# A change to a kernel

A Trainium2 kernel in raw Bass. Each change is traced through the code before it is run; then its result is given, and at the end why.

## The inputs

The reference program's inputs, by name, type and shape:

~~~text
x: float32 [12500, 128]
src: int32 [212500]
dst: int32 [212500]
edge_type_8: int32 [212500]
L0_gnn_W1_in: float32 [256, 128]
L0_gnn_b1_in: float32 [128]
L0_gnn_W2_in: float32 [128, 128]
L0_gnn_b2_in: float32 [128]
L0_gnn_W1_hid: float32 [256, 128]
L0_gnn_b1_hid: float32 [128]
L0_gnn_W2_hid: float32 [128, 128]
L0_gnn_b2_hid: float32 [128]
L0_gnn_W1_out: float32 [256, 128]
L0_gnn_b1_out: float32 [128]
L0_gnn_W2_out: float32 [128, 128]
L0_gnn_b2_out: float32 [128]
L1_gnn_weights: float32 [8, 128, 128]
~~~

## The kernel

This version passes the check below. Parts that the changes do not touch are left out, as marked.

~~~python
from contextlib import ExitStack
import numpy as np
import concourse.bass as bass
from concourse import mybir
from concourse.alu_op_type import AluOpType as ALU
F32 = mybir.dt.float32
I32 = mybir.dt.int32
BF16 = mybir.dt.bfloat16
ACT = mybir.ActivationFunctionType
AX_X = mybir.AxisListType.X
PE_ENGINE = mybir.EngineType.PE
DVE_ENGINE = mybir.EngineType.DVE
P = 128
# ... lines 14 to 19 left out
CB = 7
# ... lines 21 to 24 left out
def gnn_kernel(nc, x, src, dst, etype, params, w_rel, out):
# ... lines 26 to 35 left out
    NQ = -(-NT // P)
    NTP = NQ * P
# ... lines 38 to 40 left out
    NC = NB // CB
    NBT = NB + 1
# ... lines 43 to 55 left out
    row_dst = nc.dram_tensor("row_dst", (NTP, P), BF16).ap()
    row_cut = nc.dram_tensor("row_cut", (NTP, P), BF16).ap()
    col_src = nc.dram_tensor("col_src", (P, NTP), I32).ap()
    col_end = nc.dram_tensor("col_end", (P, NTP), F32).ap()
# ... lines 60 to 65 left out
    blk_row = nc.dram_tensor("blk_row", (NQ, P), I32).ap()
    tab_b = nc.dram_tensor("tab_b", (NB * P, P), F32).ap()
    with ExitStack() as ctx:
        def sb(name, shape, dt=F32):
            return ctx.enter_context(nc.sbuf_tensor(name, shape, dt))
        def sem(name):
            return ctx.enter_context(nc.semaphore(name))
        ps = ctx.enter_context(nc.psum_tensor("ps", [P, 8, 512], F32))
        flat = ps[:, :, :].rearrange("p b c -> p (b c)")
        agg = sb("agg", [P, NBT * P])
        tab_a = sb("tab_a", [P, NBT * 3 * P], BF16)
        blocks = sb("blocks", [1, NTP], I32)
        ident = sb("ident", [P, P])
# ... lines 79 to 87 left out
        b1row = sb("b1row", [P, 3, P])
# ... lines 89 to 101 left out
            def cut(self, n, dt=F32, parts=P):
                words = n if dt != BF16 else n // 2
                ap = self.base[0:parts, self.at:self.at + words]
                self.at += words
                assert self.at <= self.size, self.at
                return ap if dt == F32 else ap.bitcast(dt)
# ... lines 108 to 132 left out
        blk_i = a.cut(NQ, I32)
# ... lines 134 to 148 left out
        loc_b = [a.cut(P, BF16) for _ in range(2)]
        cut_b = [a.cut(P, BF16) for _ in range(2)]
        src_o = [a.cut(P, I32) for _ in range(2)]
# ... lines 152 to 154 left out
        afull = [a.cut(CB * P) for _ in range(2)]
# ... lines 156 to 164 left out
        end_o = [a.cut(P) for _ in range(2)]
# ... lines 166 to 231 left out
        assert a.at <= RUNS * NBT
# ... lines 233 to 246 left out
        acc = a.cut(NBT * P)
        zout = [a.cut(R * P) for _ in range(CB - 1)]
        zout.append(work[:, WORK - R * P:WORK])
        xt = afull
        a = Area(work, WORK)
        got = [a.cut(GT * P).rearrange("p (t f) -> p t f", f=P) for _ in range(LG)]
        off_r = [a.cut(GT * P).rearrange("p (t n) -> p t n", n=P) for _ in range(2)]
        hot_r = [a.cut(GT * P).rearrange("p (t n) -> p t n", n=P) for _ in range(4)]
# ... lines 255 to 267 stand in the diff
        s_last = sem("s_last")
        s_row0 = sem("s_row0")
        s_gp = sem("s_gp")
        s_pv = sem("s_pv")
        s_pt = sem("s_pt")
        s_blk = sem("s_blk")
# ... lines 274 to 278 left out
        s_store = [sem(f"s_store{k}") for k in range(2)]
        s_xin = [sem(f"s_xin{k}") for k in range(2)]
        s_xt = sem("s_xt")
        s_xc = sem("s_xc")
        s_xs = sem("s_xs")
        s_ta = sem("s_ta")
        s_tb = sem("s_tb")
        s_af = sem("s_af")
        s_hi = sem("s_hi")
        s_re = sem("s_re")
        s_mid = sem("s_mid")
        s_lo = sem("s_lo")
# ... lines 291 to 347 left out
        s_acc0 = sem("s_acc0")
# ... lines 349 to 355 left out
        s_fy = sem("s_fy")
        s_fd = sem("s_fd")
# ... lines 358 to 364 stand in the diff
        PV_FULL = PV_CONST + 2
        PV_WIN0 = PV_FULL + 2
        PV_START = PV_WIN0 + 4
        PV_TILES = PV_START + 4
        PV_PAST = PV_TILES + 4
        PV_BLK = PV_PAST + 6
# ... lines 371 to 375 left out
        def stage_rows():
            pairs_at = [("pair", k, j) for k in range(1, 11) for j in reversed(range(k))]
            table = pairs_at + [("sign", 11, 0)] + [("up", 11, j) for j in reversed(range(11))]
            for k in range(12, 19):
                table += [("turn", k, 0)] + [("up", k, b) for b in reversed(range(k - 11))]
                table += [("turn", k, 1)] + [("up", k, j) for j in reversed(range(11))]
            return table
        STAGES = stage_rows()
        TURNS = [u for u, row in enumerate(STAGES) if row[0] == "turn"]
# ... lines 385 to 399 left out
        assert SORT_END + 2 < NL
        def plain_before(u):
            return sum(1 for row in STAGES[:u] if row[0] != "turn")
# ... lines 403 to 415 left out
        def loop(eng, first, end):
            return nc.Fori(first, end, engines=[eng.engine], hint_back_edge=True)
        def after(eng, semaphore, value):
            if not (isinstance(value, int) and value <= 0):
                eng.wait_ge(semaphore, value)
        def blocked(ap):
            return ap.rearrange("p (b f) -> p b f", f=P)
        def part_view(c, h):
            return tab_a[:, bass.ds(c * (CB * 3 * P), CB * 3 * P)].rearrange(
                "p (b t f) -> p b t f", t=3, f=P)[:, :, h, :]
        def chunk_of(ap, c):
            return ap[:, bass.ds(c * CB * P, CB * P)]
# ... lines 428 to 431 left out
        def _(sp):
            tick = lambda: sp.sem_inc(s_tick["sp"], 1)
# ... lines 434 to 439 left out
            with nc.allow_non_contiguous_dma(reason="the last edge of each row of 128, once"):
# ... lines 441 to 444 left out
            for l in range(3):
# ... lines 446 to 448 left out
                sp.dma_start(b1row[:, l], as_row(b1).to_broadcast([P, P])).then_inc(s_w, 16)
                with nc.allow_non_contiguous_dma(reason="a bias as a column, once"):
                    sp.dma_start(b2col[:, l:l + 1], b2.rearrange("(n a) -> n a", a=1)).then_inc(s_w, 16)
# ... lines 452 to 472 stand in the diff
                tick()
                if whole:
                    sp.dma_start(xin[s], x[bass.ds(c * CB * P, CB * P), :].rearrange("(b p) f -> p b f", p=P)
                                 ).then_inc(s_xin[s], 16)
                else:
                    c0 = (NC - 1) * CB * P
                    sp.dma_start(xin[s][:, 0:CB - 1, :],
                                 x[c0:c0 + (CB - 1) * P, :].rearrange("(b p) f -> p b f", p=P)
                                 ).then_inc(s_xin[s], 16)
                    sp.dma_start(xin[s][0:LAST, CB - 1, :], x[c0 + (CB - 1) * P:N, :]).then_inc(s_xin[s], 16)
            def store_b(l, i, s):
                c = 2 * i + s
                sp.wait_ge(s_bf, l * NC + c + 2)
                tick()
                sp.dma_start(tab_b[bass.ds(c * CB * P, CB * P), :].rearrange("(b p) f -> p b f", p=P),
                             bout[s].rearrange("p (b f) -> p b f", f=P)).then_inc(s_bd[s], 16)
            for l in range(3):
# ... lines 490 to 505 stand in the diff
                            store_b(l, i, s)
                sp.wait_ge(s_lo, NC * (l + 1) + 2)
                if l == 0:
                    for s in range(2):
                        sp.wait_ge(s_store[s], 64 * (NQ // 2))
                    sp.wait_ge(s_neg, 1)
                sp.dma_start(scan_rows[SENT:SENT + 1, :], b2neg[:, l * P:(l + 1) * P]).then_inc(s_sent, 16)
                def load_two(i, k):
                    at = Lt(l, i, k)
                    for c, of in enumerate((row_dst, row_cut)):
                        sp.dma_start(two[k][:, c, :], of[bass.ds(at.g * GT, GT), :].rearrange("t e -> (t e)")
                                     .partition_broadcast(P)).then_inc(s_two[k], 16)
                def store_body(i, following):
                    for k in range(LG):
# ... lines 520 to 522 left out
                        sp.dma_start(scan_rows[bass.ds(at.g * GT * P, GT * P), :].rearrange("(p t) f -> p t f", t=GT),
# ... lines 524 to 532 left out
                else:
                    sp.wait_ge(s_tb, NC * (l + 1) + 2)
# ... lines 535 to 552 left out
                def store_blocks():
                    sp.wait_ge(s_rk, RK_BLK)
                    tick()
                    with nc.allow_non_contiguous_dma(reason="the tiles' blocks, once"):
# ... lines 557 to 563 left out
                if l == 0:
                    with loop(sp, 0, NL - 1) as i:
                        store_body(i, i + 1)
                elif l == 1:
                    with loop(sp, 0, SORT_END + 1) as i:
                        store_body(i, i + 1)
                    store_key()
                    with loop(sp, SORT_END + 1, NL - 1) as i:
# ... lines 572 to 574 left out
                else:
                    with loop(sp, 0, 8) as i:
                        store_body(i, i + 1)
                    store_pairs()
                    with loop(sp, 8, WIN_BODY) as i:
                        store_body(i, i + 1)
                    store_blocks()
                    with loop(sp, WIN_BODY, WIN_BODY + 3) as i:
                        store_body(i, i + 1)
                    for n in range(NQ // 2):
                        store_rel(n)
                        with loop(sp, WIN_BODY + 3 + 2 * n, WIN_BODY + 5 + 2 * n) as i:
                            store_body(i, i + 1)
                    with loop(sp, WIN_BODY + 3 + NQ, NL - 1) as i:
                        store_body(i, i + 1)
                store_body(NL - 1, 0 if l < 2 else None)
            def root_x(i, s, whole=True):
# ... lines 592 to 594 left out
                if whole:
                    sp.dma_start(xres[s], x[bass.ds(c * CB * P, CB * P), :].rearrange("(b p) f -> p b f", p=P)
# ... lines 597 to 603 left out
            def store_z(blk, j, count):
# ... lines 605 to 607 left out
                sp.dma_start(z_tab[bass.ds(blk * (P * R), P * R), :].rearrange("(p r) f -> p (r f)", r=R), zout[j]
# ... lines 609 to 616 left out
            with loop(sp, 0, NC // 2 - 2) as i:
# ... lines 618 to 621 left out
            root_x(NC // 2 - 1, 1, whole=False)
# ... lines 623 to 625 left out
            sp.dma_start(blocks[:, :], blk_row2.rearrange("q p -> (q p)").rearrange("(a n) -> a n", a=1)
# ... lines 627 to 631 left out
            def load_rel(i, k):
                at = Lt(0, i, k)
                sp.dma_start(meta[k], col_rel[:, bass.ds(at.g * (4 * GT), 4 * GT)]).then_inc(s_cr[k], 16)
            for k in range(LG):
                load_rel(0, k)
            with loop(sp, 0, NL - 1) as i:
# ... lines 638 to 642 left out
            def store_out(c, s):
                sp.wait_ge(s_fo, c + 1)
                tick()
                if isinstance(c, int) and c == NC - 1:
                    sp.dma_start(out[c * CB * P:c * CB * P + (CB - 1) * P, :].rearrange("(b p) f -> p b f", p=P),
                                 blocked(y_out[s][:, 0:(CB - 1) * P])).then_inc(s_out[s], 16)
                    sp.dma_start(out[(NB - 1) * P:N, :], y_out[s][0:LAST, (CB - 1) * P:CB * P]).then_inc(s_out[s], 16)
                else:
# ... lines 651 to 659 stand in the diff
            tick = lambda: pool.sem_inc(s_tick["pool"], 1)
            g.memset(pad_vals[:, 0:TAIL], NO_BLOCK).then_inc(s_gp, 1)
            exact = dict(allow_small_or_imprecise_dtypes=True)
# ... lines 663 to 670 left out
            as_elements = lambda v: v.rearrange("(a n) -> a n", a=1)
            pool.wait_ge(s_padd, 3 * 16)
            pool.wait_ge(s_pv, PV_WIN0)
            g.indirect_dma_start(win_i, None, as_elements(dst_pad),
                                 bass.IndirectOffsetOnAxis(ap=win_at, axis=1)).then_inc(s_row0, 16)
            pool.wait_ge(s_pad, 2 * 16)
            with loop(pool, 0, NQ // 2) as i:
                pool.wait_ge(s_from, i + 1)
                tick()
                for s in range(2):
                    for to, of in ((dst_w[s], dst_pad), (src_w[s], src_pad)):
# ... lines 682 to 692 stand in the diff
                else:
                    pool.wait_ge(s_res, c + 1)
                for b, rows_at in enumerate(ends_of(c)):
                    g.indirect_dma_start(xin[s][:, b, :], None, scan_rows,
# ... lines 697 to 707 stand in the diff
                    pool.wait_ge(s_bd[s], 8 * NC * (l + 1))
                if l == 0:
                    pool.wait_ge(s_lo, NC + 2)
                    g.iota(row_base, [[GT * P, NTP // GT], [1, GT]], base=1 - GT, channel_multiplier=0, **exact
                           ).then_inc(s_base, 1)
                def gather_body(i):
                    for k in range(LG):
# ... lines 715 to 719 left out
                        for t in range(GT):
                            g.indirect_dma_start(rows[k][:, t, :], None, tab_b,
                                                 bass.IndirectOffsetOnAxis(
                                                     ap=idx[at.h][:, at.j * GT + t:at.j * GT + t + 1], axis=0)
                                                 ).then_inc(s_rows[k], 16)
                def key_windows():
                    pool.wait_ge(s_rk, RK_WIN)
                    tick()
                    g.indirect_dma_start(win2_i, None, key_s.rearrange("(a n) -> a n", a=1),
                                         bass.IndirectOffsetOnAxis(ap=at2, axis=1)).then_inc(s_kwin, 16)
                def pair_windows(n):
# ... lines 731 to 733 left out
                    for s in range(2):
                        g.indirect_dma_start(win2[s].rearrange("p e f -> p (e f)"), None,
                                             pairs.rearrange("n f -> (n f)").rearrange("(a n) -> a n", a=1),
                                             bass.IndirectOffsetOnAxis(ap=from2[s], axis=1)).then_inc(s_win2[s], 16)
                if l < 2:
                    with loop(pool, 0, NL) as i:
                        gather_body(i)
                else:
                    with loop(pool, 0, 9) as i:
                        gather_body(i)
                    key_windows()
                    with loop(pool, 9, WIN_BODY) as i:
                        gather_body(i)
                    for n in range(NQ // 2):
                        pair_windows(n)
                        with loop(pool, WIN_BODY + 2 * n, WIN_BODY + 2 * n + 2) as i:
                            gather_body(i)
                    with loop(pool, WIN_BODY + NQ, NL) as i:
# ... lines 752 to 766 left out
            with loop(pool, 0, NL) as i:
                for k in range(LG):
# ... lines 769 to 772 left out
                    for t in range(GT):
                        g.indirect_dma_start(got[k][:, t, :], None, z_tab,
                                             bass.IndirectOffsetOnAxis(ap=meta_i[k][:, t:t + 1], axis=0)
                                             ).then_inc(s_got[k], 16)
# ... lines 777 to 782 stand in the diff
            last.then_inc(s_pt, 1)
            pe.wait_ge(s_pv, PV_START)
            mm(ps[0:NB, 1, 0:1], step_mat[0:NBT, 0:NB], start, start=True, stop=True).then_inc(s_pt, 1)
            pe.wait_ge(s_pv, PV_TILES)
            mm(ps[0:NB, 2, 0:1], upto_mat[0:NB, 0:NB], nt_f, start=True, stop=True).then_inc(s_pt, 1)
            pe.wait_ge(s_pv, PV_PAST)
            for q in range(NQ):
                last = mm(ps[:, 3, 2 * q:2 * q + 2], past[:, q * P:(q + 1) * P], shift2, start=True, stop=True)
            last.then_inc(s_pt, 1)
            pe.wait_ge(s_w, NW * 16)
# ... lines 793 to 803 stand in the diff
                pe.wait_ge(s_xs, cc + 1)
                pe.wait_ge(s_af, cc + 1)
                for b in range(CB):
                    last = mm(flat[:, b * P:(b + 1) * P], xs[s][:, b * P:(b + 1) * P], wd[:, l], start=True, stop=True)
                last.then_inc(s_ta, 1)
                if turn:
                    turn_x(*turn)
                pe.wait_ge(s_bf, cc + 1)
                for b in range(CB):
                    last = mm(flat[:, 1024 + b * P:1024 + (b + 1) * P], xs[s][:, b * P:(b + 1) * P], w1[:, l, 1],
                              start=True, stop=True)
                last.then_inc(s_tb, 1)
            def turn_x(l, i, s, extra=0):
# ... lines 817 to 820 left out
                for b in range(CB):
                    last = tr(flat[:, 3072 + b * P:3072 + (b + 1) * P], xin[s][:, b, :], ident[:, :])
                last.then_inc(s_xt, 1)
            def step(l, i, k, lo=False, hi=False):
                live = lambda d: not ((lo and k < d) or (hi and k >= d))
                if live(0):
                    at = Lt(l, i, k)
                    _, blk = nc.values_load_multi_w_load_instructions(
                        blocks[0:1, bass.ds(at.g * GT, GT)], engines=[PE_ENGINE], min_val=0, max_val=NB,
# ... lines 830 to 833 left out
                    for t in range(GT):
                        to = ps[:, at.s, t * P:(t + 1) * P]
                        mm(to, rows[at.k][:, t, :], ident[:, :], is_transpose=True, start=True, stop=False)
                        for h in range(3):
                            last = mm(to, tab_a[:, bass.ds(blk[t] * (3 * P) + h * P, P)],
# ... lines 839 to 853 left out
                if live(2):
# ... lines 855 to 857 left out
                    for t in range(GT):
                        last = tr(ps[:, 4 + at.s, t * P:(t + 1) * P], scan[at.s][:, t * P:(t + 1) * P], ident[:, :])
                    last.then_inc(s_p3, 1)
            def end_rows():
                pe.wait_ge(s_ec, 3)
                for q in range(NQ):
                    last = tr(flat[:, q * P:(q + 1) * P], end_at[:, q * P:(q + 1) * P], ident[:, :])
# ... lines 865 to 870 left out
            def turn_keys(n, r):
# ... lines 872 to 876 left out
                for t in range(4):
                    last = tr(ps[:, 6 + r % 2, t * P:(t + 1) * P], sort_b[u % 2][:, (4 * r + t) * P:(4 * r + t + 1) * P],
                              ident[:, :])
                last.then_inc(s_stp, 1)
            def rank_products(i, k):
                if (i, k) == (3, 0):
                    pe.wait_ge(s_rk, RK_ENDS)
                    for f in range(4):
                        last = tr(ps[0:1, 6, f * P:(f + 1) * P], tail_c[:, f:f + 1], ident[:, :])
                elif (i, k) == (4, 0):
                    pe.wait_ge(s_rk, RK_ROWS)
                    tr(ps[:, 7, 0:1], ahead[:, 0:P], ident[0:1, 0:1])
                    last = tr(ps[:, 7, 1:2], back[:, 1:P + 1], ident[0:1, 0:1])
# ... lines 890 to 906 left out
            def turn_windows(n):
                pe.wait_ge(s_wv2, 4 * n + 4)
                for s in range(2):
# ... lines 910 to 926 stand in the diff
                pe.wait_ge(s_lo, NC * (l + 1) + 2)
                for k in range(LG):
                    step(l, 0, k, lo=True)
                def plain_bodies(first, end):
                    if first < end:
                        with loop(pe, first, end) as i:
# ... lines 933 to 966 left out
            def turn_root(i, s):
                c = 2 * i + s
                pe.wait_ge(s_af, 3 * NC + c + 2)
                pe.wait_ge(s_x1c, c + 1)
                for b in range(CB):
                    last = tr(flat[:, 2048 + s * 1024 + b * P:2048 + s * 1024 + (b + 1) * P],
                              agg[:, bass.ds((c * CB + b) * P, P)], ident[:, :])
                last.then_inc(s_x1t, 1)
            wr_cols = wr_t[:, :, :].rearrange("p r j -> p (r j)")
            def relate(i, s, j):
# ... lines 977 to 983 left out
                mm(flat[:, to:to + 512], by, wr_cols[:, 0:512], start=True, stop=True)
                mm(flat[:, to + 512:to + 1024], by, wr_cols[:, 512:1024], start=True, stop=True).then_inc(s_zp, 1)
# ... lines 986 to 990 left out
            pe.sem_inc(s_x1c, 2)
# ... lines 992 to 994 left out
            pe.sem_inc(s_pr, LG)
            with loop(pe, 0, NL) as i:
# ... lines 997 to 1006 left out
        def _(act):
            tick = lambda: act.sem_inc(s_tick["act"], 1)
            a_ = nc.scalar.activation
            def copy_chunk(l, i, s):
                c = 2 * i + s
                act.wait_ge(s_xt, l * NC + c + 3)
                act.wait_ge(s_tb, l * NC + c + 1)
                tick()
                if l == 0:
                    a_(xs[s], flat[:, 3072:3072 + CB * P], ACT.Copy).then_inc(s_xs, 1)
                else:
                    a_(xs[s], flat[:, 3072:3072 + CB * P], ACT.Relu, bias=b2col[:, l - 1:l]).then_inc(s_xc, 1)
            def b_chunk(l, i, s):
                cc = l * NC + 2 * i + s
                act.wait_ge(s_tb, cc + 3)
                after(act, s_bd[s], 16 * (l * (NC // 2) + i))
                tick()
                a_(bout[s], flat[:, 1024:1024 + CB * P], ACT.Copy).then_inc(s_bf, 1)
            def high_part(l, i, s):
                c = 2 * i + s
                act.wait_ge(s_af, l * NC + c + 2)
                tick()
                a_(part_view(c, 0), blocked(afull[s]), ACT.Copy).then_inc(s_hi, 1)
            def mid_part(l, i, s):
# ... lines 1031 to 1033 left out
                a_(part_view(c, 1), blocked(afull[s]), ACT.Copy).then_inc(s_mid, 1)
# ... lines 1035 to 1038 left out
            def scale_chunk(i, s):
# ... lines 1040 to 1042 left out
                for b in range(CB):
                    last = a_(agg[:, bass.ds((c * CB + b) * P, P)], resid[s][:, b * P:(b + 1) * P], ACT.Identity,
                              scale=inv_dev[s][:, b:b + 1], bias=off_dev[s][:, b:b + 1])
                last.then_inc(s_af, 1)
            def copy_root(i, s):
# ... lines 1048 to 1050 left out
                a_(xt[s], flat[:, 2048 + s * 1024:2048 + s * 1024 + CB * P], ACT.Copy).then_inc(s_x1c, 1)
            def evict_z(i, s, j):
# ... lines 1053 to 1057 left out
                a_(zout[j][:, 0:512], flat[:, to:to + 512], ACT.Copy).then_inc(s_za, 1)
# ... lines 1059 to 1076 left out
            def chunks(l):
# ... lines 1078 to 1080 left out
                with loop(act, 1, NC // 2 - 1) as i:
# ... lines 1082 to 1087 left out
            def load_idx(l, i, h, ends=False):
                act.dma_start(idx[h], col_src[:, bass.ds((i * 2 + h) * HT, HT)]).then_inc(s_idx[h], 16)
                if ends:
                    act.dma_start(end_c[h], col_end[:, bass.ds((i * 2 + h) * HT, HT)]).then_inc(s_endc[h], 16)
            def step(l, i, k, lo=False, hi=False, following=None, wrap=False):
# ... lines 1093 to 1103 left out
                if live(2):
                    at = Lt(l, i, k, 2)
                    act.wait_ge(s_p3, at.G + 3)
                    after(act, s_st[at.s], 16 * (HG * at.n + at.k // 2))
                    a_(h2e[at.s], ps[:, 4 + at.s, :], ACT.Copy).then_inc(s_h2e, 1)
            for q in (s_h1, s_h2e):
                act.sem_inc(q, 2)
            act.sem_inc(s_bf, 1)
            for l in range(3):
                if l == 0:
                    act.wait_ge(s_pv, PV_CONST)
                    act.wait_ge(s_w, NW * 16)
                chunks(l)
                act.wait_ge(s_lo, NC * (l + 1) + 2)
                for s in range(2):
                    act.wait_ge(s_bd[s], 8 * NC * (l + 1))
                if l == 0:
                    for s in range(2):
                        act.wait_ge(s_store[s], 64 * (NQ // 2))
# ... lines 1123 to 1126 left out
                with loop(act, 1, NL - 1) as i:
# ... lines 1128 to 1133 left out
                if l == 0:
                    act.wait_ge(s_et, 1)
                    a_(row_t, flat[:, 0:NTP], ACT.Copy).then_inc(s_er, 3)
            act.sem_inc(s_za, 2)
# ... lines 1138 to 1162 left out
            act.sem_inc(s_hr, 2)
            offsets_of(0, 0)
            with loop(act, 0, NL - 1) as i:
# ... lines 1166 to 1175 left out
            def finish_chunk(c, s):
                act.wait_ge(s_fy, c + 1)
                tick()
# ... lines 1179 to 1185 stand in the diff
                              scale=o_inv[s][:, b:b + 1], bias=o_off[s][:, b:b + 1])
                last.then_inc(s_fo, 1)
# ... lines 1188 to 1195 stand in the diff
            tick = lambda: dve.sem_inc(s_tick["dve"], 1)
            done = [0]
            def pv(ins):
                done[0] += 1
                ins.then_inc(s_pv, 1)
                dve.wait_ge(s_pv, done[0])
                return done[0]
            dve.wait_ge(s_gp, GP_ALL)
            pv(v.tensor_scalar(ident[:, :], iota[:, :], pidx[:, 0:1], None, ALU.is_equal))
            pv(v.tensor_scalar(upto_mat, iota[:, :], pidx[:, 0:1], None, ALU.is_ge))
            pv(v.tensor_scalar(starts[0], iota[:, :], 1.0, pidx[:, 0:1], ALU.add, ALU.is_equal))
            pv(v.tensor_tensor(step_mat, starts[0], ident[:, :], ALU.subtract))
# ... lines 1208 to 1213 left out
            assert pv(v.memset(tab_a[:, NB * 3 * P:], 0.0)) == PV_CONST
# ... lines 1215 to 1218 left out
            assert pv(compared) == PV_FULL
            dve.wait_ge(s_pt, 1)
            pv(v.tensor_copy(cnt0, ps[0:NBT, 0, 0:1]))
            assert pv(v.tensor_scalar(win_at, cnt0, float(P), 1.0, ALU.mult, ALU.add)) == PV_WIN0
# ... lines 1223 to 1226 left out
            assert pv(v.scalar_tensor_tensor(out=start, in0=cnt0, scalar=float(P), in1=cnt1,
# ... lines 1228 to 1232 left out
            assert pv(v.tensor_copy(nt_f, nt_i)) == PV_TILES
# ... lines 1234 to 1238 left out
            assert pv(v.tensor_scalar(past, iota_j, upto, None, ALU.is_ge)) == PV_PAST
# ... lines 1240 to 1246 left out
            assert pv(v.tensor_copy(blk_i, blk_f)) == PV_BLK
            dve.wait_ge(s_w, NW * 16)
            for l in range(3):
                pv(v.tensor_tensor(wd[:, l], w1[:, l, 0], w1[:, l, 1], ALU.subtract))
            v.tensor_scalar(b2neg[:, :], b2neg[:, :], -1.0, None, ALU.mult).then_inc(s_neg, 1)
            dve.wait_ge(s_pt, 5)
            pv(v.tensor_copy(wr_t[:, :, :].rearrange("p r j -> p (r j)"), flat[:, 2048:2048 + R * P]))
            def windows(i):
# ... lines 1255 to 1261 stand in the diff
                        for s in range(2):
                            end = part(s)
                    n[0] += 1
                    end.then_inc(s_wv, 1)
                    dve.wait_ge(s_wv, i * WV + n[0])
                    tick()
                for s in range(2):
                    dve.wait_ge(s_win[s], 32 * (i + 1))
                tick()
                stage(
                    lambda s: v.tensor_copy(win_base[s], base_f[:, bass.ds(2 * i + s, 1)]),
                    lambda s: v.tensor_copy(dst_f[s], dst_w[s]),
                    lambda s: v.tensor_copy(src_f[s], src_w[s]))
                if not last:
                    windows(i + 1)
                stage(
                    lambda s: v.tensor_scalar(loc_f[s], dst_f[s][:, 1:P + 1], win_base[s], float(OUT_OF_BLOCK),
# ... lines 1279 to 1284 stand in the diff
                                              ALU.mult, ALU.add))
                for s in range(2):
                    after(dve, s_store[s], 64 * i)
                tick()
                stage(
                    lambda s: v.tensor_tensor(end_f[s], no_end[s], loc_f[s], ALU.max))
                for s in range(2):
                    v.tensor_scalar(cut_b[s], signs[s], BIG, None, ALU.mult)
                    v.tensor_copy(loc_b[s], loc_f[s])
# ... lines 1294 to 1311 stand in the diff
            def guard(l, i, s):
                c = 2 * i + s
# ... lines 1314 to 1319 left out
            def remainder(l, i, s):
                c = 2 * i + s
                dve.wait_ge(s_hi, l * NC + c + 1)
                tick()
                v.tensor_tensor(blocked(afull[s]), blocked(afull[s]), part_view(c, 0), ALU.subtract).then_inc(s_re, 1)
            def low_part(l, i, s):
                c = 2 * i + s
                dve.wait_ge(s_mid, l * NC + c + 1)
# ... lines 1328 to 1340 stand in the diff
                if l > 0 and not (isinstance(cc, int) and cc == l * NC):
                    low_part(l, *((i, 0) if s == 1 else (i - 1, 1)))
            def step(l, i, k, lo=False, hi=False):
# ... lines 1344 to 1358 left out
                if live(2):
# ... lines 1360 to 1365 left out
                    if l == 0 and at.j == HG - 1:
                        dve.wait_ge(s_found, at.G + 3)
                        tick()
                        v.tensor_copy(end_at[:, bass.ds((at.i * 2 + at.h) * HT, HT)], ps[:, 6 + at.h, 0:HT]
# ... lines 1370 to 1412 left out
            def sort_stage(u):
# ... lines 1414 to 1417 left out
                elif STAGES[u - 1][0] == "turn":
# ... lines 1419 to 1437 left out
            def evict_keys(u, r):
# ... lines 1439 to 1442 left out
                if way == 0:
                    v.tensor_tensor(blocked(to), blocked(ps[:, 6 + r % 2, :]),
                                    masks[:, phase - 12:phase - 11, :].to_broadcast([P, 4, P]), ALU.mult
# ... lines 1446 to 1448 left out
            def sort_work(i, k):
                if i == 1 and k < 4:
                    key_work(k)
                for u, when in WHEN.items():
                    if STAGES[u][0] != "turn":
# ... lines 1454 to 1463 left out
            def rank_work(i, k):
# ... lines 1465 to 1531 left out
                elif (i, k) == (6, 4):
                    rk_wait()
                    rk(v.tensor_tensor(step2, step2, ident[:, :], ALU.subtract))
# ... lines 1535 to 1537 left out
                    assert ranked[0] == RK_FULL
                elif (i, k) == (7, 6):
# ... lines 1540 to 1543 left out
                    assert ranked[0] == RK_WIN
                elif (i, k) == (9, 4):
# ... lines 1546 to 1551 left out
                    assert ranked[0] == RK_START
                elif (i, k) == (10, 4):
# ... lines 1554 to 1561 left out
                    assert ranked[0] == RK_TILES
                elif (i, k) == (11, 4):
# ... lines 1564 to 1570 left out
                    assert ranked[0] == RK_PAST
                elif (i, k) == (12, 4):
# ... lines 1573 to 1585 left out
                    assert ranked[0] == RK_BLK
# ... lines 1587 to 1596 left out
            def window_work(n, part):
# ... lines 1598 to 1609 left out
                elif part == 4:
# ... lines 1611 to 1613 left out
                    for s in range(2):
                        v.tensor_scalar(loc2[s], hi_i[s], base2_f[:, 2 * n + s:2 * n + s + 1], float(OUT_OF_BLOCK),
                                        ALU.subtract, ALU.min)
# ... lines 1617 to 1632 left out
                elif part == 10:
                    dve.wait_ge(s_wt2, n + 1)
                    for s in range(2):
                        after(dve, s_crs[s], 16 * n)
                    tick()
                    for s in range(2):
                        per = out2[s].rearrange("p (g f t) -> p f g t", f=4, t=GT)
                        turned = ps[:, 6 + s, :].rearrange("p (f g t) -> p f g t", f=4, t=GT)
                        v.tensor_copy(per[:, 0].bitcast(I32), turned[:, 0])
                        v.tensor_scalar(per[:, 1], turned[:, 1], -1.0, None, ALU.mult)
# ... lines 1643 to 1659 stand in the diff
                    for s in range(2):
                        dve.wait_ge(s_bd[s], 8 * NC)
                    v.memset(end_at, 0.0).then_inc(s_zero, 1)
# ... lines 1663 to 1675 left out
                with loop(dve, alone, NL) as i:
# ... lines 1677 to 1682 left out
            dve.sem_inc(s_res, 2)
            def evict_z(i, s, j):
# ... lines 1685 to 1687 left out
                after(dve, s_zd[j], 16 * (2 * i + s))
                tick()
                v.tensor_copy(zout[j][:, 512:1024], flat[:, to:to + 512]).then_inc(s_zv, 1)
            def norm_chunk(i, s, before=None, last=False):
# ... lines 1692 to 1705 left out
                ch(v.tensor_tensor(xin[s], xin[s], b2row[:, :].unsqueeze(1).to_broadcast([P, CB, P]), ALU.add))
# ... lines 1707 to 1720 left out
                for b in range(CB):
                    end = v.bn_stats(st6[:, b, :], resid[s][:, b * P:(b + 1) * P])
                ch(end)
                evict(4)
                chained()
                for b in range(CB):
                    end = v.bn_aggr(mv[s][:, b, :], st6[:, b, :])
                end.then_inc(s_y, 1)
# ... lines 1729 to 1731 left out
                v.reciprocal(inv_dev[s], dev[s]).then_inc(s_inv, 1)
                dve.wait_ge(s_inv, c + 1)
                tick()
# ... lines 1735 to 1742 stand in the diff
            for c in range(2, NC):
                norm_chunk(c // 2, c % 2, before=(c // 2 - 1, c % 2), last=c == NC - 1)
# ... lines 1745 to 1751 stand in the diff
            dve.sem_inc(s_acc, 3 * GT + 1)
            def rel_step(i, k):
                at = Lt(0, i, k)
                _, blk = nc.values_load_multi_w_load_instructions(
                    blocks[0:1, bass.ds(at.g * GT, GT)], engines=[DVE_ENGINE], min_val=0, max_val=NB,
# ... lines 1757 to 1759 left out
                for t in range(GT):
                    dve.wait_ge(s_acc, GT * at.g + t + 3 * GT + 1)
                    here = acc[:, bass.ds(blk[t] * P, P)]
                    v.tensor_tensor(here, ps[:, k % 4, t * P:(t + 1) * P], here, ALU.add).then_inc(s_acc, 1)
            with loop(dve, 0, NL) as i:
# ... lines 1765 to 1767 left out
            def sums(c, s):
                m = [0]
                def ch(ins):
# ... lines 1771 to 1777 stand in the diff
                    end = v.bn_stats(o_st6[s][:, b, :], y_in[s][:, b * P:(b + 1) * P])
                ch(end)
                for b in range(CB):
                    end = v.bn_aggr(o_mv[s][:, b, :], o_st6[s][:, b, :])
                end.then_inc(s_fy, 1)
            def offsets(c, s):
                dve.wait_ge(s_fd, c + 1)
                v.reciprocal(o_inv[s], o_dev[s]).then_inc(s_fi, 1)
                dve.wait_ge(s_fi, c + 1)
                v.scalar_tensor_tensor(out=o_off[s], in0=o_mv[s][:, :, 0], scalar=-1.0, in1=o_inv[s],
                                       op0=ALU.mult, op1=ALU.mult).then_inc(s_fc, 1)
# ... lines 1789 to 1796 stand in the diff
def kernel(**inputs):
    import numpy as _np
# ... lines 1799 to 1813 left out
~~~

## The check

Each version is built for the chip and then run in the instruction-level simulator with its race detector on. The run must end, and the outputs must be finite and agree with the reference within bounds. A version can fail by a data race, a semaphore race, a deadlock, NaN or inf, wrong values, a read of memory that it has not written, or a refusal by the build. The simulator fills memory that was never written with NaN and refuses most reads of bytes that still belong to an earlier tile. The race detector takes semaphore waits and drains, with what follows from them, as order. Queue order serves between TensorE's matmuls and transposes, except in the row-tile case below; on another engine it does not order a compute instruction's write after an earlier compute instruction's read, whatever the distance. It also counts as data races, when nothing orders them, two engines on one PSUM bank and 32-partition quadrant, reads included; two matmuls from different row tiles of one tiling mode into one bank and quadrant; and two Pool instructions in which different Q7 cores both read or both write the same 16 partitions, the cores being counted from each operand's start partition. A wait on an engine's compute instruction covers its earlier compute instructions. Most reads of SBUF or PSUM bytes last written under another tensor's name are refused, padding included.

## Change 1, to the kernel above

~~~diff
--- before.py
+++ after.py
@@ -255,13 +255,13 @@
         meta = [a.cut(4 * GT) for _ in range(LG)]
         meta_i = [ap.bitcast(I32) for ap in meta]
         a = Area(work, WORK)
-        y_in = [a.cut(CB * P) for _ in range(2)]
-        y_out = [a.cut(CB * P) for _ in range(2)]
-        o_st6 = [a.cut(CB * 6).rearrange("p (b s) -> p b s", s=6) for _ in range(2)]
-        o_mv = [a.cut(CB * 2).rearrange("p (b s) -> p b s", s=2) for _ in range(2)]
-        o_dev = [a.cut(CB) for _ in range(2)]
-        o_inv = [a.cut(CB) for _ in range(2)]
-        o_off = [a.cut(CB) for _ in range(2)]
+        y_in = [a.cut(CB * P) for _ in range(4)]
+        y_out = [a.cut(CB * P) for _ in range(4)]
+        o_st6 = [a.cut(CB * 6).rearrange("p (b s) -> p b s", s=6) for _ in range(4)]
+        o_mv = [a.cut(CB * 2).rearrange("p (b s) -> p b s", s=2) for _ in range(4)]
+        o_dev = [a.cut(CB) for _ in range(4)]
+        o_inv = [a.cut(CB) for _ in range(4)]
+        o_off = [a.cut(CB) for _ in range(4)]
         s_padd = sem("s_padd")
         s_pad = sem("s_pad")
         s_w = sem("s_w")
@@ -358,7 +358,7 @@
         s_fi = sem("s_fi")
         s_fc = sem("s_fc")
         s_fo = sem("s_fo")
-        s_out = [sem(f"s_out{k}") for k in range(2)]
+        s_out = [sem(f"s_out{k}") for k in range(4)]
         GP_PAD, GP_ALL = 3, 9
         SLOTS = LG
         PV_CONST = 11
@@ -452,21 +452,15 @@
                 sp.dma_start(b2neg[:, l * P:(l + 1) * P], as_row(b2)).then_inc(s_w, 16)
             sp.dma_start(b2row[:, :], as_row(params[2][3]).to_broadcast([P, P])).then_inc(s_w, 16)
             sp.dma_start(wr_raw, w_rel.rearrange("r i j -> i r j")).then_inc(s_w, 16)
-            sp.wait_ge(s_pv, PV_BLK)
-            with nc.allow_non_contiguous_dma(reason="the tiles' blocks, once"):
-                sp.dma_start(blk_row.rearrange("q p -> p q"), blk_i).then_inc(s_blk, 16)
-            sp.wait_ge(s_blk, 16)
-            sp.dma_start(blocks[:, :], blk_row.rearrange("q p -> (q p)").rearrange("(a n) -> a n", a=1)
-                         ).then_inc(s_blk, 16)
-            with loop(sp, 0, NQ // 2) as i:
+            def store_edges(i):
                 sp.wait_ge(s_wo, i + 1)
                 tick()
                 for s in range(2):
                     q = 2 * i + s
-                    sp.dma_start(row_dst[bass.ds(q * P, P), :], loc_b[s]).then_inc(s_store[s], 16)
-                    sp.dma_start(row_cut[bass.ds(q * P, P), :], cut_b[s]).then_inc(s_store[s], 16)
-                    sp.dma_start(col_src[:, bass.ds(q * P, P)], src_o[s]).then_inc(s_store[s], 16)
-                    sp.dma_start(col_end[:, bass.ds(q * P, P)], end_o[s]).then_inc(s_store[s], 16)
+                    sp.dma_start(row_dst[q * P:(q + 1) * P, :], loc_b[s]).then_inc(s_store[s], 16)
+                    sp.dma_start(row_cut[q * P:(q + 1) * P, :], cut_b[s]).then_inc(s_store[s], 16)
+                    sp.dma_start(col_src[:, q * P:(q + 1) * P], src_o[s]).then_inc(s_store[s], 16)
+                    sp.dma_start(col_end[:, q * P:(q + 1) * P], end_o[s]).then_inc(s_store[s], 16)
             def x_chunk(i, s, free, whole=True):
                 c = 2 * i + s
                 sp.wait_ge(free, c + 1)
@@ -490,16 +484,19 @@
                 if l == 0:
                     for s in range(2):
                         x_chunk(0, s, s_xt)
-                    with loop(sp, 0, NC // 2 - 2) as i:
+                    sp.wait_ge(s_pv, PV_BLK)
+                    with nc.allow_non_contiguous_dma(reason="the tiles' blocks, once"):
+                        sp.dma_start(blk_row.rearrange("q p -> p q"), blk_i).then_inc(s_blk, 16)
+                    sp.wait_ge(s_blk, 16)
+                    sp.dma_start(blocks[:, :], blk_row.rearrange("q p -> (q p)").rearrange("(a n) -> a n", a=1)
+                                 ).then_inc(s_blk, 16)
+                    for i in range(NC // 2):
+                        if i + 1 < NC // 2:
+                            x_chunk(i + 1, 0, s_xt)
+                            x_chunk(i + 1, 1, s_xt, whole=i + 2 < NC // 2)
+                        store_edges(i)
                         for s in range(2):
-                            x_chunk(i + 1, s, s_xt)
                             store_b(0, i, s)
-                    x_chunk(NC // 2 - 1, 0, s_xt)
-                    store_b(0, NC // 2 - 2, 0)
-                    x_chunk(NC // 2 - 1, 1, s_xt, whole=False)
-                    store_b(0, NC // 2 - 2, 1)
-                    for s in range(2):
-                        store_b(0, NC // 2 - 1, s)
                 else:
                     with loop(sp, 0, NC // 2) as i:
                         for s in range(2):
@@ -651,9 +648,9 @@
                     sp.dma_start(out[bass.ds(c * CB * P, CB * P), :].rearrange("(b p) f -> p b f", p=P),
                                  blocked(y_out[s])).then_inc(s_out[s], 16)
             for c in range(NC):
-                store_out(c, c % 2)
-            sp.wait_ge(s_out[0], 16 * (NC // 2))
-            sp.wait_ge(s_out[1], 16 * (NC // 2 + 1))
+                store_out(c, c % 4)
+            for k in range(4):
+                sp.wait_ge(s_out[k], 16 * (len(range(k, NC, 4)) + (k == (NC - 1) % 4)))
         @block.gpsimd
         def _(pool):
             g = nc.gpsimd
@@ -682,11 +679,6 @@
                         g.indirect_dma_start(to, None, as_elements(of),
                                              bass.IndirectOffsetOnAxis(ap=win_from[s], axis=1)
                                              ).then_inc(s_win[s], 16)
-            def low_part(c, s):
-                pool.wait_ge(s_mid, c + 1)
-                tick()
-                g.tensor_tensor(part_view(c, 2), blocked(afull[s]), part_view(c, 1), ALU.subtract
-                                ).then_inc(s_lo, 1)
             def gather_ends(l, c, s):
                 if l < 3:
                     pool.wait_ge(s_xt, l * NC + c + 1)
@@ -697,11 +689,7 @@
                                          bass.IndirectOffsetOnAxis(ap=rows_at, axis=0)).then_inc(s_g[s], 16)
             pool.sem_inc(s_lo, 2)
             for l in range(3):
-                if l == 0:
-                    with loop(pool, 0, NC // 2) as i:
-                        for s in range(2):
-                            low_part(2 * i + s, s)
-                else:
+                if l > 0:
                     for c in range(NC):
                         gather_ends(l, c, c % 2)
                 for s in range(2):
@@ -777,6 +765,8 @@
         @block.tensor
         def _(pe):
             mm, tr = pe.matmul, pe.transpose
+            for q in (s_xt, s_tb):
+                pe.sem_inc(q, 2)
             pe.wait_ge(s_pv, PV_FULL)
             for c in range(LC):
                 last = mm(ps[0:NBT, 0, 0:1], full[:, c, :], ones[:, :], start=(c == 0), stop=(c == LC - 1))
@@ -793,11 +783,11 @@
             for r in range(R):
                 last = tr(flat[:, 2048 + r * P:2048 + (r + 1) * P], wr_raw[:, r, :], ident[:, :])
             last.then_inc(s_pt, 1)
-            with loop(pe, 0, NQ // 2) as i:
+            def turn_edges(i):
                 pe.wait_ge(s_wv, (i + 1) * WV)
                 for s in range(2):
                     for f, v in enumerate((src_f[s], end_f[s])):
-                        last = tr(ps[:, 6 + s, f * P:(f + 1) * P], v, ident[:, :])
+                        last = tr(ps[:, 4 + s, f * P:(f + 1) * P], v, ident[:, :])
                 last.then_inc(s_wt, 1)
             def products(l, i, s, turn=None):
                 cc = l * NC + 2 * i + s
@@ -910,17 +900,23 @@
                     for f, of in enumerate((row2[s], loc2[s], inv2[s], neg2[s])):
                         last = tr(ps[:, 6 + s, f * P:(f + 1) * P], of, ident[:, :])
                 last.then_inc(s_wt2, 1)
-            for q in (s_xt, s_tb):
-                pe.sem_inc(q, 2)
             pe.sem_inc(s_p1, SLOTS)
             for q in (s_p2, s_p3, s_found):
                 pe.sem_inc(q, 2)
             for l in range(3):
                 turn_x(l, 0, 0)
-                with loop(pe, 0, NC // 2 - 1) as i:
-                    products(l, i, 0, turn=(l, i, 1))
-                    products(l, i, 1, turn=(l, i + 1, 0))
+                if l == 0:
+                    for i in range(NC // 2 - 1):
+                        products(0, i, 0, turn=(0, i, 1))
+                        turn_edges(i)
+                        products(0, i, 1, turn=(0, i + 1, 0))
+                else:
+                    with loop(pe, 0, NC // 2 - 1) as i:
+                        products(l, i, 0, turn=(l, i, 1))
+                        products(l, i, 1, turn=(l, i + 1, 0))
                 products(l, NC // 2 - 1, 0, turn=(l, NC // 2 - 1, 1, 16))
+                if l == 0:
+                    turn_edges(NC // 2 - 1)
                 products(l, NC // 2 - 1, 1)
                 if l == 0:
                     pe.wait_ge(s_blk, 32)
@@ -1179,7 +1175,7 @@
                 a_(o_dev[s], o_mv[s][:, :, 1], ACT.Sqrt, bias=eps[:, :]).then_inc(s_fd, 1)
             def scale_out(c, s):
                 act.wait_ge(s_fc, c + 1)
-                after(act, s_out[s], 16 * (c // 2))
+                after(act, s_out[s], 16 * (c // 4))
                 tick()
                 for b in range(CB):
                     last = a_(y_out[s][:, b * P:(b + 1) * P], y_in[s][:, b * P:(b + 1) * P], ACT.Identity,
@@ -1188,8 +1184,8 @@
             finish_chunk(0, 0)
             for c in range(NC):
                 if c + 1 < NC:
-                    finish_chunk(c + 1, (c + 1) % 2)
-                scale_out(c, c % 2)
+                    finish_chunk(c + 1, (c + 1) % 4)
+                scale_out(c, c % 4)
         @block.vector
         def _(dve):
             v = nc.vector
@@ -1255,7 +1251,7 @@
                 for s in range(2):
                     last = v.tensor_copy(win_from[s], from_i[:, bass.ds(2 * i + s, 1)])
                 last.then_inc(s_from, 1)
-            def edge_pair(i, last=False):
+            def edge_pair(i, between, last=False):
                 n = [0]
                 def stage(*parts):
                     for part in parts:
@@ -1279,6 +1275,7 @@
                                               ALU.subtract, ALU.min),
                     lambda s: v.tensor_tensor(starts[s], dst_f[s][:, 1:P + 1], dst_f[s][:, 0:P], ALU.not_equal),
                     lambda s: v.tensor_tensor(stops[s], dst_f[s][:, 1:P + 1], dst_f[s][:, 2:P + 2], ALU.not_equal))
+                between()
                 stage(
                     lambda s: v.tensor_scalar(signs[s], starts[s], -2.0, 1.0, ALU.mult, ALU.add),
                     lambda s: v.tensor_scalar(no_end[s], stops[s], -float(OUT_OF_BLOCK), float(OUT_OF_BLOCK),
@@ -1294,18 +1291,12 @@
                 dve.wait_ge(s_wt, i + 1)
                 tick()
                 for s in range(2):
-                    v.tensor_copy(src_o[s], ps[:, 6 + s, 0:P])
-                    end = v.tensor_copy(end_o[s], ps[:, 6 + s, P:2 * P])
+                    v.tensor_copy(src_o[s], ps[:, 4 + s, 0:P])
+                    end = v.tensor_copy(end_o[s], ps[:, 4 + s, P:2 * P])
                 end.then_inc(s_wo, 1)
                 assert n[0] == WV
+            assert NQ == NC
             windows(0)
-            edge_pair(0)
-            with loop(dve, 1, NQ // 2 - 1) as i:
-                edge_pair(i)
-            edge_pair(NQ // 2 - 1, last=True)
-            for s in range(2):
-                dve.wait_ge(s_store[s], 64 * (NQ // 2))
-            dve.wait_ge(s_blk, 32)
             for q in (s_scan, s_ends, s_ecol):
                 dve.sem_inc(q, 2)
             dve.sem_inc(s_af, 1)
@@ -1328,13 +1319,24 @@
                 tick()
                 v.tensor_tensor(part_view(c, 2), blocked(afull[s]), part_view(c, 1), ALU.subtract
                                 ).then_inc(s_lo, 1)
+            def add_bias(l, s):
+                v.tensor_tensor(blocked(afull[s]), blocked(flat[:, 0:CB * P]),
+                                b1row[:, l:l + 1, :].to_broadcast([P, CB, P]), ALU.add).then_inc(s_af, 1)
+            def first_sums(i, s):
+                dve.wait_ge(s_ta, 2 * i + s + 1)
+                dve.wait_ge(s_lo, 2 * i + s + 1)
+                tick()
+                add_bias(0, s)
+            def first_parts(i):
+                remainder(0, i, 0)
+                if i > 0:
+                    low_part(0, i - 1, 1)
             def table_step(l, i, s, last=False):
                 cc = l * NC + 2 * i + s
                 dve.wait_ge(s_ta, cc + 1)
                 dve.wait_ge(s_lo, cc + 1)
                 tick()
-                v.tensor_tensor(blocked(afull[s]), blocked(flat[:, 0:CB * P]),
-                                b1row[:, l:l + 1, :].to_broadcast([P, CB, P]), ALU.add).then_inc(s_af, 1)
+                add_bias(l, s)
                 if l > 0 and not last:
                     guard(l, *((i, 1) if s == 0 else (i + 1, 0)))
                 remainder(l, i, s)
@@ -1643,17 +1645,27 @@
                         last = v.tensor_copy(per[:, 2:4], turned[:, 2:4])
                     last.then_inc(s_wo2, 1)
             for l in range(3):
-                if l > 0:
+                if l == 0:
+                    for i in range(NC // 2):
+                        first_sums(i, 0)
+                        edge_pair(i, lambda: first_parts(i), last=i + 1 == NQ // 2)
+                        first_sums(i, 1)
+                        low_part(0, i, 0)
+                        remainder(0, i, 1)
+                else:
                     guard(l, 0, 0)
                     table_step(l, 0, 0)
                     table_step(l, 0, 1)
-                with loop(dve, 0 if l == 0 else 1, NC // 2 - 1) as i:
+                    with loop(dve, 1, NC // 2 - 1) as i:
+                        for s in range(2):
+                            table_step(l, i, s)
                     for s in range(2):
-                        table_step(l, i, s)
-                for s in range(2):
-                    table_step(l, NC // 2 - 1, s, last=(s == 1))
-                if l > 0:
-                    low_part(l, NC // 2 - 1, 1)
+                        table_step(l, NC // 2 - 1, s, last=(s == 1))
+                low_part(l, NC // 2 - 1, 1)
+                if l == 0:
+                    for s in range(2):
+                        dve.wait_ge(s_store[s], 64 * (NQ // 2))
+                    dve.wait_ge(s_blk, 32)
                 if l == 0:
                     dve.wait_ge(s_lo, NC + 2)
                     dve.wait_ge(s_tb, NC + 2)
@@ -1735,8 +1747,8 @@
                 v.scalar_tensor_tensor(out=off_dev[s], in0=mv[s][:, :, 0], scalar=-1.0, in1=inv_dev[s],
                                        op0=ALU.mult, op1=ALU.mult).then_inc(s_scl, 1)
                 evict(6)
+                v.memset(chunk_of(acc, c) if c + 1 < NC else acc[:, c * CB * P:], 0.0).then_inc(s_acc0, 1)
                 assert m[0] == NVC
-            v.memset(acc, 0.0).then_inc(s_acc0, 1)
             dve.sem_inc(s_zv, 2)
             norm_chunk(0, 0)
             norm_chunk(0, 1)
@@ -1745,7 +1757,7 @@
             for s in range(2):
                 for j in range(CB):
                     evict_z(NC // 2 - 1, s, j)
-            dve.wait_ge(s_acc0, 1)
+            dve.wait_ge(s_acc0, NC)
             dve.wait_ge(s_blk2, 32)
             for j in range(CB):
                 dve.wait_ge(s_zd[j], 16 * NC)
@@ -1771,7 +1783,7 @@
                     m[0] += 1
                     ins.then_inc(s_fv, 1)
                     dve.wait_ge(s_fv, NC * NVC + c * 2 + m[0])
-                after(dve, s_fo, c - 1)
+                after(dve, s_fo, c - 3)
                 ch(v.scalar_tensor_tensor(out=y_in[s], in0=acc[:, c * CB * P:(c + 1) * CB * P], scalar=0.0,
                                           in1=agg[:, c * CB * P:(c + 1) * CB * P], op0=ALU.max, op1=ALU.add))
                 for b in range(CB):
@@ -1789,8 +1801,8 @@
             sums(0, 0)
             for c in range(NC):
                 if c + 1 < NC:
-                    sums(c + 1, (c + 1) % 2)
-                offsets(c, c % 2)
+                    sums(c + 1, (c + 1) % 4)
+                offsets(c, c % 4)
 _LAYERS = ("in", "hid", "out")
 _INS = ["x", "src", "dst", "edge_type_8"] + [
     f"L0_gnn_{p}_{l}" for l in _LAYERS for p in ("W1", "b1", "W2", "b2")] + ["L1_gnn_weights"]
~~~

### Trace

1. Hunks in order.
- y_in, y_out, o_st6, o_mv, o_dev, o_inv, o_off, s_out: 2 slots become 4.
- SP: the edge store loop becomes `store_edges(i)`; the blk_row round trip moves after `x_chunk(0, s)`; layer 0 is unrolled with x_chunk, store_edges and store_b.
- SP output: slot c % 4 and new final waits.
- Pool: layer-0 `low_part` removed.
- PE: s_xt and s_tb preset first; edge transposes move from banks 6,7 to 4,5 and between layer-0 products.
- ACT: finish_chunk and scale_out on c % 4.
- DVE: edge_pair gets `between()`; add_bias, first_sums and first_parts are new; layer 0 is interleaved; the s_store/s_blk waits move later; acc is cleared per chunk; s_acc0 target is NC; `after(dve, s_fo, c - 3)`.

2. Space in the output phase. y_in + y_out = 8*896 = 7168 words, and the small tiles are 4*(42+14+21) = 308, so 7476 words. The relation phase in the same `work` already holds got, off_r, hot_r and meta. A bank holds GT=4 tiles and k reaches at least 6; with LG=8 those are 4096+1024+2048+128 = 7296 words. WORK itself is left out. It also holds the table and norm buffers, several pairs of 896 words, so an overflow by 180 words looks unlikely, but it is not disproved.

3. Do the wider output slots overwrite live relation data? y_out now lies over off_r and hot_r, and o_* over meta. DVE writes y_in only after its last `s_acc` step, which follows the last PE product, which follows the gathers and hot tiles. ACT writes y_out after `act.wait_ge(s_fc, c + 1)`, which DVE raises later still. Closed by that chain.

4. Output slot reuse. c=4 writes y_in[0]: `after(dve, s_fo, c - 3)` is s_fo>=1, so scale_out(0) is finished. c=13 needs s_fo>=10, scale_out(9). y_out[0] at c=4 needs s_out[0]>=16, which store 0 gives. o_dev[0] rewritten by ACT at c=4 waits s_fy>=5; sums(4) is issued after offsets(0) on DVE, and a wait covers earlier instructions. Final waits for NC=14, for instance: slot 1 has 1,5,9,13 plus the extra DMA, 5*16 = 80, and `k == (NC - 1) % 4` adds exactly that one. The last wait before DVE's sums(c+1) needs s_fo for c-3, whose offsets are already issued, so no cycle.

5. acc clearing. norm_chunk runs for 0, 1, then 2..NC-1: NC increments. The last clears `acc[:, c * CB * P:]`, including block NB. Relation steps start after `dve.wait_ge(s_acc0, NC)`. The memset does not use `ch`, so NVC is untouched. It only comes later than the old one, so readers of the previous contents are covered.

6. s_lo without Pool. Pool still adds 2. DVE at c=0,1 waits 1 and 2. At c=2 it waits 3: low_part(0,0,0) has been issued, low_part(0,0,1) has not, so exactly 2+1. At c=3 it waits 4, and first_parts(1) has issued low(1). At the end the count is NC+2, as Pool, SP, ACT and PE expect. No wait can be met by another mix, because from c=1 on the total issued equals the value waited for, and at c=0 only the preset is issued. afull[s] is thus free of ACT's mid read too, since low_part waited s_mid.

7. PSUM. Layer 0 products use flat 0..895 (banks 0,1), 1024..1919 (2,3) and 3072..3967 (6,7). `ps[:, 4 + s, ...]` is banks 4,5. These held the wr transposes, which DVE copied through pv before windows(0), and turn_edges waits `(i + 1) * WV`. turn_edges(1) overwrites banks 4,5 after s_wv>=2*WV; those increments come after DVE's copies of pair 0, so they are covered.

8. Setup banks 0..3. Formerly the first s_wv wait kept products off them. Can products(0,0,0) now write bank 0 while DVE reads counts? It waits `s_af, cc + 1` = 1, and DVE's `sem_inc(s_af, 1)` follows all pv calls, each with its own wait. turn_x(0,0,0) may run earlier, but only in banks 6,7, and no printed setup line reads them. wd and wr_t are also ordered by s_af. Closed.

9. Deadlock, first trip. SP loads x chunks 0,1 (s_xt preset 2), waits PV_BLK, loads chunks 2,3 (s_xt>=3 and 4: turns 0 and 1, both before turn_edges(0)), then waits s_wo>=1. PE: turn 0, products 0, turn 1, then s_wv>=WV. DVE: first_sums(0,0), two edge stages, then remainder needs s_hi>=1, from high_part with s_af>=2 (1 preset, 1 added). Does ACT reach it? copy chunk 1 needs s_xt>=4 and s_tb>=2; b_chunk 0 needs s_tb>=3; all precede turn_edges(0). The order inside `chunks` is left out.

10. Middle trip i=3. DVE waits s_store>=192: store_edges(2), which SP reaches after x_chunk(3,1) with s_xt>=8, the turn of chunk 5 inside products(0,2,0), before turn_edges(2). b_chunk(3,0) needs s_bd[0]>=48, store_b(0,2,0), right after store_edges(2). PE products(0,3,0) needs s_bf>=7, b_chunk 5, whose buffer needs store_b(0,1,1). All lie behind work already done.

11. ACT order against DVE. In later layers DVE does remainder(cc) before low(cc-1), so ACT may run high(cc) before mid(cc-1). In layer 0 add(2i+1) comes before low(2i), and add(2i+2) is preceded by low(2i) and remainder(2i+1). high(2i+1) therefore always has its sum before mid(2i) is demanded. No cycle in either order.

12. Last trip, i = NC//2-1. x_chunk was called with `whole=i + 2 < NC // 2` false one trip earlier; PE's turn carries the extra 16; turn_edges follows products(...,0); `last=True` stops windows. low_part(0, NC//2-1, 1) closes s_lo. DVE then waits s_store and s_blk before step work. `assert NQ == NC` cannot be evaluated from the printed lines. Pair loops need both even, and acc plus six zout tiles suggest about 98 blocks, NC = 14, which is compatible.

13. Edge buffers. Is src_f overwritten while PE turns it? DVE waited `s_wt, i + 1` before the next pair. loc_b and cut_b are rewritten after `after(dve, s_store[s], 64 * i)`. win_from is rewritten after s_win>=32*(i+1).

14. Overlay risk. xin, xs, bout and parts of tab_a are now written while setup or edge buffers live. Their cuts are largely left out. The printed ones put loc_b, cut_b, src_o, afull and end_o interleaved, with no reset visible. ACT and SP keep s_store waits only after the table phase, which fits table buffers disjoint from edge buffers. No overlap is shown.

15. Weighing. No printed line yields a fault. The riskiest access is PE's first product into bank 0, closed by `pe.wait_ge(s_af, cc + 1)` behind DVE's preset. Residual doubt is hidden overlay and the NQ assertion. The forecast is that the version passes.

Verdict before the run: it passes the check (chance of passing: 77 in 100).

### Result

The version deadlocked.

~~~text
DeadlockException: Deadlock detected!
simulate(): machine quiescent with 13 timeline(s) still parked — deadlock:
  Core 0: DVE waits for PL, PL waits for DVE.
  The program has branches, so an instruction said to be still to come may never run.
  Core 0: DVE is stuck at I-62203 (EventSemaphore, just before kernel.py:1323): s_lo (Sem128) is 0 and must be >= 1. PL I-3822 (EventSemaphore, just before kernel.py:699) would add 2, but comes 11 instructions after I-3807, where PL is stuck; 26 more instructions would add to it.
  Core 0: PL is stuck at I-3807 (EventSemaphore, just before kernel.py:679): s_from (Sem109) is 1 and must be >= 2. DVE I-62217 (TensorCopy, kernel.py:1252) would add 1, but comes 11 instructions after I-62203, where DVE is stuck; 5 more instructions would add to it.
  Core 0: SP is stuck at I-94 (EventSemaphore, just before kernel.py:460): s_wo (Sem114) is 0 and must be >= 1. DVE I-62249 (TensorCopy, kernel.py:1295) would add 1, but comes 38 instructions after I-62203, where DVE is stuck; 6 more instructions would add to it.
  Core 0: ACT is stuck at I-59860 (EventSemaphore, just before kernel.py:1025): s_af (Sem124) is 1 and must be >= 2. DVE I-62204 (TensorTensor, kernel.py:1323) woul
~~~

## Trying a fix

DVE is parked in `first_sums(0, 0)` with `s_lo` at 0, needing 1. Pool would add 2, but is parked at `pool.wait_ge(s_from, i + 1)` with `s_from` 1, needing 2. `windows(0)` supplied that 1; the next comes from `windows(1)` inside `edge_pair(0, ...)`, behind DVE's own wait. Pool's `pool.sem_inc(s_lo, 2)` stands after its whole window loop, so the two wait in a ring; SP (`s_wo`) and ACT (`s_af`) follow. The message is cut within ACT's line. Interleaving layer 0 with the edge pairs set this off: PE's presets moved up, this one did not. With the waits and the interleaving kept, the repair must credit `s_lo` before the first sums, independently of that loop. DVE's preset list fits: DVE now makes every other increment of `s_lo`.

~~~diff
--- before.py
+++ after.py
@@ -688,5 +688,4 @@
                     g.indirect_dma_start(xin[s][:, b, :], None, scan_rows,
                                          bass.IndirectOffsetOnAxis(ap=rows_at, axis=0)).then_inc(s_g[s], 16)
-            pool.sem_inc(s_lo, 2)
             for l in range(3):
                 if l > 0:
@@ -1298,5 +1297,5 @@
             assert NQ == NC
             windows(0)
-            for q in (s_scan, s_ends, s_ecol):
+            for q in (s_scan, s_ends, s_ecol, s_lo):
                 dve.sem_inc(q, 2)
             dve.sem_inc(s_af, 1)
~~~

DVE presets `s_lo` to 2 before its first wait; each later low part adds 1, so the final NC + 2 is unchanged. Pool's windows then advance with `s_from`. The build has already accepted the output-area size and `NQ == NC`. Remaining risks are hidden by the deadlock: overlays of table and edge buffers, and ACT's left-out order in `chunks` beyond the first trip. The printed waits show neither as a fault, so passing is likelier than not. Chance of passing: 80 in 100.

The patched version passed the check.

The run confirms that the ring is gone and that no other fault the check looks for was hidden behind it; the patched version was not run on a chip. The patch cures the fault: DVE's preset needs nothing from Pool's window loop, and the patch gives up no part of the interleaving. The `NC + 2` named above is the count of `s_lo` at the end of layer 0; each later layer adds NC more. Raising the same preset on Pool ahead of `with loop(pool, 0, NQ // 2) as i:` should also serve.

## Why change 1 failed

The rule comes from the code and the message: a wait can only be met by an increment that its engine reaches. In the kernel before the change DVE ran every `edge_pair` before its first wait on `s_lo`, so Pool could finish its loop and reach its preset.

A chip would be harmed too, though it was not run: no increment can arrive, and the Trainium skill's page on debugging hangs names unsatisfiable semaphore waits as a cause of kernel hangs.

The trace in hindsight. Step 6 went wrong. It wrote "Pool still adds 2" and "DVE at c=0,1 waits 1 and 2" and counted totals, assuming without checking that Pool had already reached the preset. "No wait can be met by another mix" concerned the sum, not when Pool gets there.

Step 9 traced SP, PE, DVE and ACT for deadlock and left Pool out. It passed `first_sums(0,0)` without its s_lo wait and went on to "two edge stages". Step 13 touched Pool only for the reuse of `win_from`.

Step 15 repeated the error with "No printed line yields a fault". Running the printed Pool and DVE queues side by side to Pool's second trip would have shown the ring. The patched version leaves the waits as they were and moves only the preset.

To carry over. When a phase is interleaved with an earlier one, find for each wait that now comes sooner, or whose increments now come later, where the increments it needs stand on their engines' queues, presets by `sem_inc` included. Check that every wait ahead of those increments can be met without the waiting engine's later work.
